# A change to a kernel

A Trainium2 kernel in raw Bass. Each change is traced through the code before it is run; then its result is given, and at the end why.

## The inputs

From the reference program:

~~~python
kernel_name = 'mk_flamingo_gated_d1_seqx_r2_7b05c7'
~~~

The reference program's inputs, by name, type and shape:

~~~text
x: float32 [4, 2048, 512]
ctx_1024: float32 [4, 154, 512]
g_xattn: float32 [1]
g_ffn: float32 [1]
L0_xattn_Wq: float32 [512, 512]
L0_xattn_bq: float32 [512]
L0_xattn_Wkv: float32 [1024, 512]
L0_xattn_bkv: float32 [1024]
L0_xattn_Wo: float32 [512, 512]
L0_xattn_bo: float32 [512]
L0_ffn_w1: float32 [2048, 512]
L0_ffn_b1: float32 [2048]
L0_ffn_w2: float32 [512, 2048]
L0_ffn_b2: float32 [512]
~~~

## The kernel

This version passes the check below. Parts that the changes do not touch are left out, as marked.

~~~python
from contextlib import ExitStack
import concourse.bass as bass
from concourse import mybir
F32 = mybir.dt.float32
F16 = mybir.dt.float16
F8 = mybir.dt.float8e4
U32 = mybir.dt.uint32
ALU = mybir.AluOpType
ACT = mybir.ActivationFunctionType
AX = mybir.AxisListType
ABSMAX = bass.bass_isa.ReduceOp.absmax
P = 128
C = 512
KT = C // P
NH, DH = 16, 32
GH = P // DH
HID = 2048
HT = HID // P
TILES = 4
CHUNK = TILES * P
DMA = 16
STACK = 3
HALF_COLS = CHUNK // 2
PASSES = ((0, 0), (0, 1), (1, 0))
XS = 256.0
LN_EPS = 1e-5
TINY = 1e-30
PROB_LOG = 4.1588830833596715
SHIFT = 2.0 ** 14
Q_LOG, K_LOG = 10, 12
W_LOG = 13
PERIOD = 28
XLOAD_AT = [-40, -38, -36, -34]
LN1_STAT_AT = [-33, -30, -27, -24]
LN1_APPLY_AT = [-32, -29, -26, -23]
XSPLIT_AT = [-31, -28, -25, -22]
XTURN_AT = [-30, -27, -24, -21]
Q_AT = [-12, -10, -8, -6]
STACK_OUT_AT = [-8, -4]
STACK_IN_AT = [-7, -3]
MAX_AT = [-10, -9, -8, -7, -6, -5, -4, -3, -2, -1, 2, 3, 4, 5, 10, 11]
SHIFT_AT = [-3, 11]
KBLK_AT = [-15]
KST_AT = [-16, -2]
VBLK_AT = [-24]
LEFT_AT = [0, 7, 14, 21]
MAIN_AT = [7 * m + 1 + h for m in range(KT) for h in range(GH)]
LEFT_AWAY_AT = [2, 9, 16, 23]
LEFT_BACK_AT = [3, 10, 17, 24]
VALUE_AT = [7, 14, 21, 28]
NORMAL_AT = [7, 8, 14, 15, 21, 22, 28, 29]
SPLIT_Y_AT = [9, 16, 23, 30]
RELOAD_AT = [28, 29, 30, 31]
RESID_AT = [30, 31, 32, 33]
O_AT = [33, 34, 35, 36]
LN2_AT = [34, 35, 36, 37]
X2TURN_AT = [35, 36, 37, 38]
HIDDEN_AT = [41, 42, 43, 45, 47, 49, 51, 52, 53, 54, 55, 56, 57, 58, 59, 60]
FFN_AT = [65, 66, 67, 68]
STORE_AT = [66, 67, 68, 69]
FIRST, LAST = -12, 70
MAX_OWN = {0: [-12, -11, -10, -9, -8, -7, -6, -5, -4, -3, -2, -1, 0, 1, 2, 3], 1: [18, 19, 20, 21, 22, 23, 24, 25, 27, 29, 30, 30, 33, 34, 38, 39]}
SHIFT_OWN = {0: [-4, 4], 1: [26, 42]}
LN1_STAT_OWN = {1: [-1, 1, 3, 5]}
LN1_APPLY_OWN = {1: [1, 4, 6, 7]}
XSPLIT_OWN = {1: [3, 7, 11, 11]}
XTURN_OWN = {1: [5, 10, 15, 15]}
Q_OWN = {1: [16, 17, 21, 27]}
STACK_OUT_OWN = {1: [19, 27]}
STACK_IN_OWN = {1: [21, 31]}
SPLIT_Y_OWN = {0: [12, 16, 25, 30]}
RELOAD_OWN = {0: [19, 23, 25, 28]}
RESID_OWN = {0: [27, 32, 33, 35]}
O_OWN = {0: [33, 35, 36, 37]}
LN2_OWN = {0: [35, 36, 37, 38]}
X2TURN_OWN = {0: [36, 39, 39, 39]}
KV_STEPS = {4: [-4, -4, -3, -2], 5: [-1, 1, 1, 2], 6: [3, 5, 5, 6], 7: [5, 5, 6, 7], 8: [8, 8, 9, 9], 9: [9, 10, 10, 11], 10: [11, 12, 12, 12], 11: [14, 15, 15, 16], 12: [18, 19, 19, 19]}
Q_STEPS = {2: [-12, -11, -10, -9], 3: [-8, -7, -6, -5]}
KSTACK_AT = {0: -12, 1: -11, 2: -10, 3: -9, 4: -8, 5: -7, 6: -6, 7: -5}
KEYS_OUT_AT = {0: 21}
GATE_AT = {0: -4}
BIAS_AT = {0: -3}
W1_SUM = {1: -9, 2: -7, 3: -2}
WQ_HI = {0: -8}
WQ_LO = {0: -1}
W_FOLD = {0: 1}
WO_HI = {0: 15}
WO_LO = {0: 18}
W1_HI = {0: 11, 1: 20, 2: 24, 3: 30}
W1_LO = {0: 13, 1: 26, 2: 26, 3: 38}
W2_LOAD = {0: 27, 1: 47, 2: 49, 3: 53}
W2_PART = {0: 43, 1: 49, 2: 52, 3: 56}
def build(nc, x, ctx_t, g_xattn, g_ffn, wq_t, bq, wk_t, bk, wv_t, bv, wo_t, bo, w1_t, b1, w2_t, b2, out):
    NB, NK = ctx_t.shape[2], ctx_t.shape[3]
    NCH = x.shape[0] // CHUNK
    CPB = NCH // NB
    LEFT = NK - P
    KW = P + DH
    HALF = NB // 2 * NK
    HK = 2 * NK
    x_dram = x.rearrange("(n p) d -> n p d", p=P)
    out_dram = out.rearrange("(n p) d -> n p d", p=P)
    with ExitStack() as es:
        def sb(name, shape, dt):
            return es.enter_context(nc.sbuf_tensor(name, shape, dt))
        def sem(name):
            return es.enter_context(nc.semaphore(name))
        w1 = sb("w1", [P, 4, 2, KT, C], F16)
        w2 = sb("w2", [P, HT, C], F8)
        wq = sb("wq", [P, 2, KT, C], F16)
        wo = sb("wo", [P, 2, KT, C], F16)
        kst = sb("kst", [P, 2, KT, NB * NK], F16)
        kcat = sb("kcat", [P, NH, KW], F16)
        kblk = sb("kblk", [P, KT, GH * NK], F16)
        vmain = sb("vmain", [P, NB, 2, C], F16)
        vleft = sb("vleft", [P, 2, C], F16)
        ones = sb("ones", [P, DH], F16)
        vstack = sb("vstack", [P, 2, C], F16)
        ones_stack = sb("ones_stack", [P, DH], F16)
        pstack = sb("pstack", [P, GH, CHUNK], F16)
        qstack = sb("qstack", [P, NH, CHUNK], F16)
        qparts = sb("qparts", [P, 2, KT, CHUNK], F16)
        resid = sb("resid", [P, 2, TILES, C], F32)
        xin = sb("xin", [P, TILES, C], F32)
        x16 = sb("x16", [P, 2, 2, C], F16)
        xT = sb("xT", [P, 2, KT, CHUNK], F16)
        late_a = sb("late_a", [P, 2048], F32)
        late_b = sb("late_b", [P, 2048], F32)
        pmain = sb("pmain", [P, GH, 2, CHUNK], F16)
        pleft = sb("pleft", [P, 2, CHUNK], F16)
        p32 = sb("p32", [P, 2, CHUNK], F32)
        y32 = sb("y32", [P, CHUNK], F32)
        yT = sb("yT", [P, 2, KT, CHUNK], F16)
        xn2 = sb("xn2", [P, C], F32)
        x2_16 = sb("x2_16", [P, 2, 2, C], F16)
        ffn16 = sb("ffn16", [P, C], F16)
        q32 = sb("q32", [P, CHUNK], F32)
        gbo = sb("gbo", [P, C], F32)
        bq2 = sb("bq2", [P, C], F16)
        smax = sb("smax", [P, 2, 2 * GH, TILES], F32)
        neg16 = sb("neg16", [P, 32], F16)
        negT = sb("negT", [P, 2, 32], F16)
        bns = sb("bns", [P, 2, 6], F32)
        mv1 = sb("mv1", [P, TILES, 2], F32)
        mv2 = sb("mv2", [P, TILES, 2], F32)
        rs1 = sb("rs1", [P, TILES, 2], F32)
        rs2 = sb("rs2", [P, TILES, 2], F32)
        minus_half = sb("minus_half", [P, 1], F32)
        prob_log = sb("prob_log", [P, 1], F32)
        bias_in = sb("bias_in", [P, 12], F32)
        b1_sb = sb("b1_sb", [P, HT], F32)
        gates = sb("gates", [P, 2], F32)
        bias_s = sb("bias_s", [P, 8], F32)
        mag = sb("mag", [P, 32], F32)
        fold_a = sb("fold_a", [P, 32], F32)
        fold_b = sb("fold_b", [P, 8], F32)
        sums = sb("sums", [P, 32], F32)
        amax = sb("amax", [P, 32], F32)
        pw = sb("pw", [P, 8], F32)
        rp = sb("rp", [P, 8], F32)
        ident = sb("ident", [P, P], F32)
        ident16 = sb("ident16", [P, P], F16)
        sc = sb("sc", [P, 16], F32)
        wsc = sb("wsc", [P, 4, 2], F32)
        q_rows = nc.dram_tensor("q_rows", (2, 2, P, 2, CHUNK), F16).ap()
        k_rows = nc.dram_tensor("k_rows", (2, P, KT, NB * NK), F16).ap()
        left_rows = nc.dram_tensor("left_rows", (2, P, 2, CHUNK), F16).ap()
        x2T = late_a[:].bitcast(F16).rearrange("p (a k t) -> p a k t", a=2, k=KT)
        hT = late_b[:].bitcast(F8).rearrange("p (j t) -> p j t", j=HT)
        resid_stage = [resid[:, n].rearrange("p t n -> p (t n)") for n in range(2)]
        w2_raw = w2[:].rearrange("p j n -> p (j n)").bitcast(F32)
        wq_raw = yT[:].rearrange("p a k t -> p (a k t)").bitcast(F32)
        wo_raw = resid_stage[1]
        w1_stage = [resid_stage[0], late_a[:], late_b[:], w2_raw]
        w2_stage = resid_stage[1]
        w1_flat = w1[:].rearrange("p q a k n -> p (q a k n)").bitcast(F32)
        WKV, CTX = KT * C, KT * NB * NK
        wk_raw, wv_raw = w1_flat[:, 0:WKV], w1_flat[:, WKV:2 * WKV]
        ctx_raw = w1_flat[:, 2 * WKV:2 * WKV + CTX]
        ctx_left = w1_flat[:, 2 * WKV + CTX:2 * WKV + CTX + KT * NB * LEFT]
        xT_raw = xT[:].rearrange("p a k t -> p (a k t)").bitcast(F32).rearrange("p (k t) -> p k t", k=KT)
        kv_stage = x2_16[:].rearrange("p t a n -> p (t a n)").bitcast(F32)
        bv32 = xn2[:]
        b2_raw = x16[:, 1].rearrange("p a n -> p (a n)").bitcast(F32)
        def bank(name):
            return es.enter_context(nc.psum_tensor(name, [P, 512], F32))
        m_ps = es.enter_context(nc.psum_tensor("m_ps", [P, 2, 512], F32))
        s_ps = [bank("s_ps0"), bank("s_ps1")]
        d_ps = bank("d_ps")
        y_ps = bank("y_ps")
        ring = [bank("ring0"), bank("ring1")]
        score_view = m_ps[:, :, 0:HK].rearrange("p a (h k) -> p a h k", h=2)
        x_in = [sem(f"x_in{t}") for t in range(TILES)]
        resid_in = [sem(f"resid_in{t}") for t in range(TILES)]
        stored = [sem(f"stored{t}") for t in range(TILES)]
        stack_in = [sem("stack_in0"), sem("stack_in1")]
        stack_out = [sem("stack_out0"), sem("stack_out1")]
        keys_out = sem("keys_out")
        shift_in = [sem("shift_in0"), sem("shift_in1")]
        xt_in = [sem("xt_in0"), sem("xt_in1")]
        x2t_in = [sem("x2t_in0"), sem("x2t_in1")]
        kblk_in, vstack_in = sem("kblk_in"), sem("vstack_in")
        left_away, left_back = sem("left_away"), sem("left_back")
        kcat_in = [sem("kcat_in0"), sem("kcat_in1")]
        ln1_bn, ln1_stats, ln1_var, ln1_rs, ln1_done = (sem("ln1_" + n) for n in ("bn", "stats", "var", "rs", "done"))
        ln2_bn, ln2_stats, ln2_var, ln2_rs, ln2_done = (sem("ln2_" + n) for n in ("bn", "stats", "var", "rs", "done"))
        x_hi_done, x_split = sem("x_hi_done"), sem("x_split")
        x2_hi_done, x2_split = sem("x2_hi_done"), sem("x2_split")
        q_done, q_moved, q_hi, q_lo = sem("q_done"), sem("q_moved"), sem("q_hi"), sem("q_lo")
        scored, maxed, negated, shifted = sem("scored"), sem("maxed"), sem("negated"), sem("shifted")
        lifted, exped, prob_lo = sem("lifted"), sem("exped"), sem("prob_lo")
        den_done, inverted = sem("den_done"), sem("inverted")
        valued, y_scaled, y_hi_done, y_lo_done = sem("valued"), sem("y_scaled"), sem("y_hi_done"), sem("y_lo_done")
        o_done, o_moved, resid_ready = sem("o_done"), sem("o_moved"), sem("resid_ready")
        hid_done, hid_moved = sem("hid_done"), sem("hid_moved")
        ffn_done, ffn_moved, out_ready = sem("ffn_done"), sem("ffn_moved"), sem("out_ready")
        w_in = {n: sem("in_" + n) for n in ("bias", "bv", "gates", "small", "ctx", "wq", "wk", "wv", "wo")}
        w1_in = [sem(f"w1_in{n}") for n in range(4)]
        w2_in = sem("w2_in")
        cleared, row_set, ident_zero = sem("cleared"), sem("row_set"), sem("ident_zero")
        kblk_set, kstacked, kcat_set, bias_set = sem("kblk_set"), sem("kstacked"), sem("kcat_set"), sem("bias_set")
        chain = sem("chain")
        ident_done, turned, turn_moved = sem("ident_done"), sem("turned"), sem("turn_moved")
        scaled, gate_done, left_ready, wq_hi, wq_ready = (
            sem("scaled"), sem("gate_done"), sem("left_ready"), sem("wq_hi"), sem("wq_ready"))
        kv_done, kv_moved, kv_hi, kv_lo = sem("kv_done"), sem("kv_moved"), sem("kv_hi"), sem("kv_lo")
        summed = sem("summed")
        wo_hi_done, wo_ready, w1_hi, w1_ready, w2_ready = (
            sem("wo_hi_done"), sem("wo_ready"), sem("w1_hi"), sem("w1_ready"), sem("w2_ready"))
        KV_JOBS = ([("k", m, 0) for m in range(KT)] + [("left", 0, 0), ("v", 0, 0)]
                   + [("k", m, 1) for m in range(KT)] + [("v", b, 0) for b in range(1, NB)])
        EARLY = KT + 2
        W1_ORDER = sorted(W1_HI, key=W1_HI.get)
        def run(stage_fn, at, b, own={}):
            for c, beats in own.items():
                for k, beat in enumerate(beats):
                    if beat == b:
                        stage_fn(c, k)
            for k, r in enumerate(at):
                c, rest = divmod(b - r, PERIOD)
                if rest == 0 and 0 <= c < NCH and c not in own:
                    stage_fn(c, k)
        def once(stage_fn, at, b):
            for n, beat in at.items():
                if beat == b:
                    stage_fn(n)
        def steps_of(table, stage_fn, b):
            for n, beats in table.items():
                for k, beat in enumerate(beats):
                    if beat == b:
                        stage_fn(n, k)
        def run_batch(stage_fn, at, b):
            for k, r in enumerate(at):
                c, rest = divmod(b - r, PERIOD)
                if rest == 0 and 0 < c < NCH and c % CPB == 0:
                    stage_fn(c // CPB, k)
        turn_bank = [s_ps[0][:], s_ps[1][:], m_ps[:, 0, :], m_ps[:, 1, :]]
        first_bank = {("kv", 0, 0): y_ps, ("kv", 0, 1): d_ps, ("q", 0, 0): s_ps[0], ("q", 0, 1): s_ps[1]}
        stack_bank = [y_ps, d_ps]
        ring_jobs = [("kv", 0, 2), ("kv", 0, 3), ("q", 0, 2), ("q", 0, 3)]
        for beat in range(FIRST, (NCH - 1) * PERIOD + LAST):
            steps_of(KV_STEPS, lambda n, k: ring_jobs.append(("kv", 0, n)) if k == 0 else None, beat)
            for kind, at, own in (("q", Q_AT, Q_OWN), ("o", O_AT, O_OWN), ("h", HIDDEN_AT, {}),
                                  ("f", FFN_AT, {})):
                run(lambda c, k: ring_jobs.append((kind, c, k)) if (kind, c) != ("q", 0) else None, at, beat, own)
        ring_place = {job: n for n, job in enumerate(ring_jobs)}
        def ring_bank(kind, c, k):
            if (kind, c, k) in first_bank:
                return first_bank[kind, c, k]
            return ring[ring_place[kind, c, k] % 2]
        def group(c, m):
            return c * KT + m
        def unit(c, m, u):
            return group(c, m) * (GH + 1) + u
        def q_stage(c, m):
            if c:
                return q32[:]
            return (p32[:, 0, :], p32[:, 1, :], q32[:], y32[:])[m]
        def kv32(n):
            return kv_stage[:, n % 2 * C:(n % 2 + 1) * C]
        def kv_parts(n):
            kind, m, h = KV_JOBS[n]
            if kind == "k":
                return [kst[:, a, m, h * HALF:(h + 1) * HALF] for a in range(2)], P, HALF
            if kind == "v":
                return [vmain[:, m, a, :] for a in range(2)], P, C
            return [vleft[0:NB * LEFT, a, :] for a in range(2)], NB * LEFT, C
        block = es.enter_context(nc.Block())
        @block.sync
        def _(sp):
            def x_load(c, t):
                if c == 1:
                    sp.wait_ge(turned, t + 1)
                elif c:
                    sp.wait_ge(x_split, (c - 2) * TILES + t + 1)
                sp.dma_start(xin[:, t, :], x_dram[c * TILES + t]).then_inc(x_in[t], DMA)
            def turn_x(c, t):
                if t == 0:
                    sp.wait_ge(q_done, c * KT)
                for part, split in enumerate((x_hi_done, x_split)):
                    sp.wait_ge(split, (c - 1) * TILES + t + 1)
                    sp.dma_start_transpose(xT[:, part, :, t * P:t * P + P], x16[:, t % 2, part, :]
                                           ).then_inc(xt_in[t % 2], DMA)
            def turn_x2(c, t):
                if t == 0 and c:
                    sp.wait_ge(hid_done, c * HT)
                if t == 0 and c == 0:
                    sp.wait_ge(w1_ready, W1_ORDER.index(1) + 1)
                for part, split in enumerate((x2_hi_done, x2_split)):
                    sp.wait_ge(split, c * TILES + t + 1)
                    sp.dma_start_transpose(x2T[:, part, :, t * P:t * P + P], x2_16[:, t % 2, part, :]
                                           ).then_inc(x2t_in[t % 2], DMA)
            def lifted_before(c, pair):
                if c:
                    sp.wait_ge(lifted, unit(c - 1, 2 * pair + 2, 0))
            def q_out(c, pair):
                sp.wait_ge(q_lo, c * KT + 2 * pair + 2)
                sp.dma_start(q_rows[pair].rearrange("a p m n -> p a m n"), qparts[:, :, 2 * pair:2 * pair + 2, :]
                             ).then_inc(stack_out[pair], DMA)
            def q_in(c, pair):
                sp.wait_ge(stack_out[pair], (c + 1) * DMA)
                lifted_before(c, pair)
                rows = q_rows[pair].rearrange("a (g d) m n -> a d m g n", g=GH)
                for r in range(STACK):
                    for m in range(2):
                        sp.dma_start(qstack[DH * r:DH * r + DH, 8 * pair + GH * m:8 * pair + GH * m + GH, :],
                                     rows[r // 2, :, m]).then_inc(stack_in[pair], DMA)
            def shift_row(c, pair):
                sp.wait_ge(shifted, 2 * c + pair + 1)
                lifted_before(c, pair)
                row = qstack[96:97, 8 * pair:8 * pair + 8, :].rearrange("o h (t a i) -> o a (h t) i", t=TILES, a=4)
                for a in range(4):
                    sp.dma_start(row[:, a], negT[32 * a:32 * a + 32, pair, :]).then_inc(shift_in[pair], DMA)
            def keys_diagonal(b, k):
                sp.wait_ge(scored, b * CPB * 16)
                if b == 2:
                    sp.wait_ge(kv_lo, EARLY + KT)
                for h in range(GH):
                    sp.dma_start(kblk[DH * h:DH * h + DH, :, h * NK:(h + 1) * NK],
                                 kst[DH * h:DH * h + DH, 0, :, b * NK:(b + 1) * NK]).then_inc(kblk_in, DMA)
            def keys_out_all(n):
                sp.wait_ge(kv_lo, EARLY + KT)
                sp.dma_start(k_rows.rearrange("a p m k -> p a m k"), kst[:]).then_inc(keys_out, DMA)
            def keys_stacked(b, pair):
                sp.wait_ge(keys_out, DMA)
                lifted_before(b * CPB, pair)
                rows = k_rows.rearrange("a (g d) m k -> a d m g k", g=GH)
                for r in range(STACK):
                    for m in range(2):
                        sp.dma_start(kcat[DH * r:DH * r + DH, 8 * pair + GH * m:8 * pair + GH * m + GH, 0:NK],
                                     rows[r % 2, :, 2 * pair + m, :, b * NK:(b + 1) * NK]).then_inc(kcat_in[pair], DMA)
            def values_stacked(b, k):
                if b > 1:
                    sp.wait_ge(valued, (b - 1) * CPB * KT)
                if b == 0:
                    sp.wait_ge(kv_lo, KT + 1)
                for r in range(STACK):
                    sp.dma_start(vstack[DH * r:DH * r + LEFT, b % 2, :], vleft[LEFT * b:LEFT * b + LEFT, r // 2, :]
                                 ).then_inc(vstack_in, DMA)
            def left_out(c, m):
                g = group(c, m)
                sp.wait_ge(prob_lo, unit(c, m, 0) + 1)
                if g >= 2:
                    sp.wait_ge(left_back, (g - 1) * STACK * DMA)
                sp.dma_start(left_rows[g % 2], pleft[:]).then_inc(left_away, DMA)
            def left_in(c, m):
                g = group(c, m)
                sp.wait_ge(left_away, (g + 1) * DMA)
                if g:
                    sp.wait_ge(valued, g)
                rows = left_rows[g % 2].rearrange("(h k) a n -> a k h n", h=GH)
                for r in range(STACK):
                    sp.dma_start(pstack[DH * r:DH * r + DH], rows[r % 2]).then_inc(left_back, DMA)
            def reload(c, t):
                if c >= 2:
                    sp.wait_ge(stored[t], (c - 1) * DMA)
                elif t == 0 and c:
                    sp.wait_ge(w2_ready, 4)
                elif t == 0:
                    sp.wait_ge(w1_ready, W1_ORDER.index(0) + 1)
                sp.dma_start(resid[:, c % 2, t, :], x_dram[c * TILES + t]).then_inc(resid_in[t], DMA)
            def store(c, t):
                sp.wait_ge(out_ready, c * TILES + t + 1)
                sp.dma_start(out_dram[c * TILES + t], resid[:, c % 2, t, :]).then_inc(stored[t], DMA)
            def w1_load(n):
                sp.dma_start(w1_stage[n], w1_t[:, n].rearrange("p k n -> p (k n)")).then_inc(w1_in[n], DMA)
            def w2_load(n):
                if n:
                    sp.wait_ge(w2_ready, n)
                else:
                    sp.wait_ge(wo_ready, 1)
                sp.dma_start(w2_stage, w2_t[:, 4 * n:4 * n + 4].rearrange("p k n -> p (k n)")).then_inc(w2_in, DMA)
# ... lines 393 to 415 left out
            q_in(0, 0)
            for beat in range(FIRST, (NCH - 1) * PERIOD + LAST):
                if beat == KV_STEPS[4][3]:
                    values_stacked(0, 0)
# ... lines 420 to 433 left out
                run_batch(keys_stacked, KST_AT, beat)
                run(store, STORE_AT, beat)
                once(w2_load, W2_LOAD, beat)
            for t in range(TILES):
                sp.wait_ge(stored[t], NCH * DMA)
        @block.tensor
        def _(pe):
            def product(dst, lhs, rhs, n_k):
                for k in range(n_k):
                    for p, (a, b) in enumerate(PASSES):
                        last = pe.matmul(dst, lhs(a, k), rhs(b, k), start=(k == 0 and p == 0),
                                         stop=(k == n_k - 1 and p == 2))
                return last
            def ring_free(kind, c, k):
                if (kind, c, k) in first_bank or ring_place[kind, c, k] < 2:
                    return
                place = ring_place[kind, c, k]
                before, c0, k0 = ring_jobs[place - 2]
                if before == "q":
                    pe.wait_ge(q_moved, c0 * KT + k0 + 1)
                elif before == "o":
                    pe.wait_ge(o_moved, c0 * TILES + k0 + 1)
                elif before == "h":
                    pe.wait_ge(hid_moved, c0 * HT + k0 + 1)
                elif before == "f":
                    pe.wait_ge(ffn_moved, c0 * TILES + k0 + 1)
                else:
                    pe.wait_ge(kv_moved, k0 + 1)
            def turn(t):
                if t == 0:
                    pe.wait_ge(ident_done, 1)
                pe.wait_ge(ln1_done, t + 1)
                for k in range(KT):
                    last = pe.transpose(turn_bank[t][:, k * P:k * P + P], xin[:, t, k * P:k * P + P], ident[:])
                last.then_inc(turned, 1)
            def keys_values(n, k):
                kind, m, h = KV_JOBS[n]
                if k == 0:
                    if n == 0:
                        pe.wait_ge(w_in["ctx"], DMA)
                        pe.wait_ge(w_in["wk"], DMA)
                    if n == KT:
                        pe.wait_ge(w_in["wv"], DMA)
                        pe.wait_ge(left_ready, 1)
                    ring_free("kv", 0, n)
                dst = ring_bank("kv", 0, n)
                if kind == "k":
                    cols = k * NB * NK + h * HALF
                    last = pe.matmul(dst[:, 0:HALF], wk_raw[:, k * C + m * P:k * C + m * P + P],
                                     ctx_raw[:, cols:cols + HALF], start=(k == 0), stop=(k == KT - 1))
                elif kind == "v":
                    cols = k * NB * NK + m * NK
                    last = pe.matmul(dst[:], ctx_raw[:, cols:cols + P], wv_raw[:, k * C:k * C + C],
                                     start=(k == 0), stop=(k == KT - 1))
                else:
                    last = pe.matmul(dst[0:NB * LEFT, :], ctx_left[:, k * NB * LEFT:(k + 1) * NB * LEFT],
                                     wv_raw[:, k * C:k * C + C], start=(k == 0), stop=(k == KT - 1))
                if k == KT - 1:
                    last.then_inc(kv_done, 1)
            def first_query(m, k):
                if m == 0 and k == 0:
                    pe.wait_ge(w_in["wq"], DMA)
                    pe.wait_ge(turn_moved, TILES)
                if k == 0:
                    ring_free("q", 0, m)
                last = pe.matmul(ring_bank("q", 0, m)[:], wq_raw[:, k * C + m * P:k * C + m * P + P],
                                 xT_raw[:, k, :], start=(k == 0), stop=(k == KT - 1))
                if k == KT - 1:
                    last.then_inc(q_done, 1)
            def stack_keys(n):
                pair, g = divmod(n, GH)
                if n == 0:
                    pe.wait_ge(row_set, 3)
                    pe.wait_ge(cleared, 1)
                if g == 0:
                    pe.wait_ge(kv_lo, 2 * pair + 2)
                if n >= 2:
                    pe.wait_ge(kcat_set, n - 1)
                for r in range(STACK):
                    last = pe.matmul(stack_bank[n % 2][DH * r:DH * r + DH, 0:HK], ident16[:, DH * g:DH * g + DH],
                                     kst[:, r % 2, 2 * pair:2 * pair + 2, 0:NK], start=True, stop=True)
                last.then_inc(kstacked, 1)
            def query(c, m):
                ring_free("q", c, m)
                if m == 0:
                    for landed in xt_in:
                        pe.wait_ge(landed, c * TILES * DMA)
                if m == 0 and c == 1:
                    pe.wait_ge(wq_ready, 1)
                product(ring_bank("q", c, m)[:], lambda a, k: wq[:, a, k, m * P:m * P + P],
                        lambda b, k: xT[:, b, k, :], KT).then_inc(q_done, 1)
            def rank(c, u):
                m, t = divmod(u, TILES)
                pe.wait_ge(q_hi, c * KT + m + 1)
                if c + u:
                    pe.wait_ge(maxed, c * 16 + u)
                else:
                    pe.wait_ge(turn_moved, TILES)
                if u == 0 and c < CPB:
                    pe.wait_ge(kblk_set, GH)
                elif u == 0:
                    pe.wait_ge(kblk_in, c // CPB * GH * DMA)
                for half in range(2):
                    last = pe.matmul(m_ps[:, half, 0:HK], qparts[:, 0, m, t * P:t * P + P],
                                     kblk[:, m, half * HK:(half + 1) * HK], start=True, stop=True)
                last.then_inc(scored, 1)
            def lift_ready(c, m, u):
                n = unit(c, m, u)
                if n >= 2:
                    pe.wait_ge(exped, n - 1)
                else:
                    pe.wait_ge(q_moved, n + 1)
                if m % 2 == 0 and u == 0:
                    pe.wait_ge(stack_in[m // 2], (c + 1) * 2 * STACK * DMA)
                    pe.wait_ge(shift_in[m // 2], (c + 1) * 4 * DMA)
                    if c < CPB:
                        pe.wait_ge(kcat_set, (m // 2 + 1) * GH)
                    else:
                        pe.wait_ge(kcat_in[m // 2], c // CPB * 2 * STACK * DMA)
            def lift_left(c, m):
                lift_ready(c, m, 0)
                dst = s_ps[unit(c, m, 0) % 2]
                for h in range(GH):
                    last = pe.matmul(dst[DH * h:DH * h + DH, :], kcat[0:97, GH * m + h, P:KW],
                                     qstack[0:97, GH * m + h, :], start=True, stop=True)
                last.then_inc(lifted, 1)
            def lift_main(c, k):
                m, h = divmod(k, GH)
                lift_ready(c, m, 1 + h)
                pe.matmul(s_ps[unit(c, m, 1 + h) % 2][:], kcat[0:97, GH * m + h, 0:P],
                          qstack[0:97, GH * m + h, :], start=True, stop=True).then_inc(lifted, 1)
            def value(c, m):
                g, b = group(c, m), c // CPB
                pe.wait_ge(prob_lo, unit(c, m, GH) + 1)
                if g:
                    pe.wait_ge(inverted, 2 * g)
                if m == 0:
                    pe.wait_ge(vstack_in, (b + 1) * STACK * DMA)
                    pe.wait_ge(kv_lo, EARLY if b == 0 else len(KV_JOBS))
                if g == 0:
                    pe.wait_ge(kcat_set, 2 * GH)
                    pe.wait_ge(cleared, 1)
                pe.wait_ge(left_back, (g + 1) * STACK * DMA)
                for part in range(2):
                    for h in range(GH):
                        pe.matmul(d_ps[DH * h:DH * h + DH, :], ones[:], pmain[:, h, part, :],
                                  start=(part == 0), stop=False)
                for h in range(GH):
                    last = pe.matmul(d_ps[DH * h:DH * h + DH, :], ones_stack[0:96, :], pstack[0:96, h, :],
                                     start=False, stop=True)
                last.then_inc(den_done, 1)
                if g:
                    pe.wait_ge(y_scaled, 2 * g)
                for p, (a, q) in enumerate(PASSES):
                    for h in range(GH):
                        head = GH * m + h
                        pe.matmul(y_ps[DH * h:DH * h + DH, :], vmain[:, b, a, DH * head:DH * head + DH],
                                  pmain[:, h, q, :], start=(p == 0), stop=False)
                for h in range(GH):
                    head = GH * m + h
                    last = pe.matmul(y_ps[DH * h:DH * h + DH, :], vstack[0:96, b % 2, DH * head:DH * head + DH],
                                     pstack[0:96, h, :], start=False, stop=True)
                last.then_inc(valued, 1)
            def project(c, t):
                if t == 0:
                    pe.wait_ge(y_lo_done, (c + 1) * KT)
                    if c == 0:
                        pe.wait_ge(wo_ready, 1)
                ring_free("o", c, t)
                product(ring_bank("o", c, t)[:], lambda a, k: yT[:, a, k, t * P:t * P + P],
                        lambda b, k: wo[:, b, k, :], KT).then_inc(o_done, 1)
            def hidden(c, j):
                if j == 0:
                    for landed in x2t_in:
                        pe.wait_ge(landed, (c + 1) * TILES * DMA)
                if c == 0 and j % 4 == 0:
                    pe.wait_ge(w1_ready, W1_ORDER.index(j // 4) + 1)
                ring_free("h", c, j)
                product(ring_bank("h", c, j)[:], lambda a, k: w1[:, j // 4, a, k, j % 4 * P:j % 4 * P + P],
                        lambda b, k: x2T[:, b, k, :], KT).then_inc(hid_done, 1)
            def ffn_out(c, t):
                if t == 0:
                    pe.wait_ge(hid_moved, (c + 1) * HT)
                    if c == 0:
                        pe.wait_ge(w2_ready, 4)
                ring_free("f", c, t)
                for j in range(HT):
                    last = pe.matmul(ring_bank("f", c, t)[:], hT[:, j, t * P:t * P + P], w2[:, j, :],
                                     start=(j == 0), stop=(j == HT - 1))
                last.then_inc(ffn_done, 1)
            for t in range(TILES):
                turn(t)
            for n in range(KT):
                for k in range(KT):
                    keys_values(n, k)
            for m in range(2):
                for k in range(KT):
                    first_query(m, k)
            for beat in range(FIRST, (NCH - 1) * PERIOD + LAST):
                run(lift_left, LEFT_AT, beat)
                run(value, VALUE_AT, beat)
                run(lift_main, MAIN_AT, beat)
                run(rank, MAX_AT, beat, MAX_OWN)
                once(stack_keys, KSTACK_AT, beat)
                steps_of(Q_STEPS, first_query, beat)
                steps_of(KV_STEPS, keys_values, beat)
                run(lambda c, m: query(c, m) if c else None, Q_AT, beat, Q_OWN)
                run(project, O_AT, beat, O_OWN)
                run(hidden, HIDDEN_AT, beat)
                run(ffn_out, FFN_AT, beat)
        @block.scalar
        def _(act):
            def flat(ap):
                return ap.rearrange("p k n -> p (k n)")
            def keys_values(n):
                act.wait_ge(kv_moved, n + 1)
                parts, rows, cols = kv_parts(n)
                nc.scalar.copy(parts[0], kv32(n)[0:rows, 0:cols]).then_inc(kv_hi, 1)
            def move_turned(t):
                act.wait_ge(turned, t + 1)
                nc.scalar.copy(xT_raw[:, :, t * P:t * P + P], turn_bank[t].rearrange("p (k t) -> p k t", k=KT)
                               ).then_inc(turn_moved, 1)
            def wq_hi_part(n):
                act.wait_ge(scaled, 1)
                nc.scalar.activation(flat(wq[:, 0]), wq_raw, ACT.Identity, scale=sc[:, 2:3]).then_inc(wq_hi, 1)
            def magnitudes(n):
                act.wait_ge(w_in["wo"] if n == 4 else w1_in[n], DMA)
                if n < 4:
                    act.wait_ge(summed, n + 1)
                nc.scalar.activation(flat(wo[:, 1]), wo_raw if n == 4 else w1_stage[n], ACT.Abs,
                                     accum_out=sums[:, n:n + 1]).then_inc(summed, 1)
            def w1_hi_part(n):
                act.wait_ge(scaled, 2)
                act.wait_ge(kv_done, len(KV_JOBS) if n else EARLY + KT)
                nc.scalar.activation(flat(w1[:, n, 0]), w1_stage[n], ACT.Identity, scale=wsc[:, n, 0:1]
                                     ).then_inc(w1_hi, 1)
            def stack_keys(n):
                pair, g = divmod(n, GH)
                act.wait_ge(kstacked, n + 1)
                nc.scalar.copy(kcat[0:96, 8 * pair + g:8 * pair + 8:GH, 0:NK],
                               stack_bank[n % 2][0:96, 0:HK].rearrange("p (h k) -> p h k", h=2)).then_inc(kcat_set, 1)
            def gate(n):
                act.wait_ge(w_in["gates"], 2 * DMA)
                nc.scalar.activation(sc[:, 8:10], gates[:], ACT.Tanh).then_inc(gate_done, 1)
            def w2_part(n):
                act.wait_ge(w2_in, (n + 1) * DMA)
                if n == 0:
                    act.wait_ge(w1_ready, 4)
                nc.scalar.activation(w2[:, 4 * n:4 * n + 4, :].rearrange("p k n -> p (k n)"),
                                     w2_stage, ACT.Copy, saturate=False).then_inc(w2_ready, 1)
            def wo_hi(n):
                act.wait_ge(scaled, 2)
                nc.scalar.activation(flat(wo[:, 0]), wo_raw, ACT.Identity, scale=sc[:, 10:11]).then_inc(wo_hi_done, 1)
            def exps(c, m, u, dst):
                n = unit(c, m, u)
                act.wait_ge(lifted, n + 1)
                nc.scalar.activation(dst, s_ps[n % 2][:], ACT.Exp, bias=prob_log[:, 0:1], scale=sc[:, 7:8])
                if n >= 2:
                    act.wait_ge(prob_lo, n - 1)
                nc.scalar.activation(p32[:, n % 2, :], s_ps[n % 2][:], ACT.Exp, bias=prob_log[:, 0:1],
                                     scale=sc[:, 7:8]).then_inc(exped, 1)
            def exp_left(c, m):
                if group(c, m):
                    act.wait_ge(left_away, group(c, m) * DMA)
                exps(c, m, 0, pleft[:, 0, :])
            def exp_main(c, k):
                m, h = divmod(k, GH)
                if group(c, m):
                    act.wait_ge(valued, group(c, m))
                exps(c, m, 1 + h, pmain[:, h, 0, :])
            def relu(c, j):
                act.wait_ge(hid_done, c * HT + j + 1)
                if j == 0:
                    if c:
                        act.wait_ge(ffn_done, c * TILES)
                    else:
                        act.wait_ge(w1_ready, W1_ORDER.index(2) + 1)
                        act.wait_ge(w_in["small"], 3 * DMA)
                nc.scalar.activation(hT[:, j, :], ring_bank("h", c, j)[:], ACT.Relu, bias=b1_sb[:, j:j + 1],
                                     scale=wsc[:, j // 4, 1:2], saturate=False).then_inc(hid_moved, 1)
            def x_hi(c, t):
                act.wait_ge(ln1_done, c * TILES + t + 1)
                if (c - 1) * 2 + t // 2:
                    act.wait_ge(xt_in[t % 2], ((c - 1) * 2 + t // 2) * 2 * DMA)
                elif t == 1:
                    act.wait_ge(bias_set, 2)
                nc.scalar.copy(x16[:, t % 2, 0, :], xin[:, t, :]).then_inc(x_hi_done, 1)
            def x2_hi(c, t):
                act.wait_ge(ln2_done, c * TILES + t + 1)
                if c * 2 + t // 2:
                    act.wait_ge(x2t_in[t % 2], (c * 2 + t // 2) * 2 * DMA)
                else:
                    act.wait_ge(kv_lo, len(KV_JOBS))
                nc.scalar.copy(x2_16[:, t % 2, 0, :], xn2[:]).then_inc(x2_hi_done, 1)
            def query_hi(c, m):
                act.wait_ge(q_moved, c * KT + m + 1)
                if c:
                    act.wait_ge(scored, (c - 1) * 16 + 4 * m + 4)
                    act.wait_ge(stack_in[m // 2], c * 2 * STACK * DMA)
                nc.scalar.copy(qparts[:, 0, m, :], q_stage(c, m)).then_inc(q_hi, 1)
            def y_hi(c, m):
                act.wait_ge(y_scaled, 2 * group(c, m) + 2)
                if m == 0 and c:
                    act.wait_ge(o_done, c * TILES)
                elif m == 0:
                    act.wait_ge(wq_ready, 1)
                    act.wait_ge(q_done, KT)
                nc.scalar.copy(yT[:, 0, m, :], y32[:]).then_inc(y_hi_done, 1)
            act.wait_ge(row_set, 2)
            nc.scalar.activation(kcat[96:97, :, 0:NK], minus_half[96:97, 0:1].to_broadcast([1, NH, NK]), ACT.Copy,
                                 scale=-2.0 * SHIFT).then_inc(row_set, 1)
            for t in range(TILES):
                move_turned(t)
            act.wait_ge(cleared, 1)
            magnitudes(4)
            magnitudes(0)
            for n in range(KT):
                keys_values(n)
            for m in range(2):
                query_hi(0, m)
            for beat in range(FIRST, (NCH - 1) * PERIOD + LAST):
                run(exp_left, LEFT_AT, beat)
                run(exp_main, MAIN_AT, beat)
                run(y_hi, SPLIT_Y_AT, beat, SPLIT_Y_OWN)
                run(x2_hi, LN2_AT, beat, LN2_OWN)
                steps_of(KV_STEPS, lambda n, k: keys_values(n) if k == KT - 1 else None, beat - 1)
                run(lambda c, m: query_hi(c, m) if c else None, Q_AT, beat, Q_OWN)
                run(relu, HIDDEN_AT, beat)
                run(lambda c, t: x_hi(c, t) if c else None, XSPLIT_AT, beat, XSPLIT_OWN)
                once(stack_keys, KSTACK_AT, beat)
                steps_of(Q_STEPS, lambda m, k: query_hi(0, m) if k == KT - 1 else None, beat - 1)
                once(wq_hi_part, WQ_HI, beat)
                once(gate, GATE_AT, beat)
                once(magnitudes, W1_SUM, beat)
                once(wo_hi, WO_HI, beat)
                once(w1_hi_part, W1_HI, beat)
                once(w2_part, W2_PART, beat)
        @block.vector
        def _(dve):
            steps = [0]
            def link(ins):
                steps[0] += 1
                ins.then_inc(chain, 1)
                dve.wait_ge(chain, steps[0])
            def magnitude(col, src):
                link(nc.vector.tensor_reduce(mag[:, col:col + 1], src, AX.X, ALU.max, apply_absolute_value=True))
            def fold(columns):
                link(nc.vector.transpose(fold_a[:], columns[:]))
                link(nc.vector.tensor_reduce(fold_b[:, 0:1], fold_a[:], AX.X, ALU.max))
                for q in range(1, GH):
                    last = nc.vector.tensor_copy(fold_b[0:DH, q:q + 1], fold_b[DH * q:DH * q + DH, 0:1])
                link(last)
                link(nc.vector.tensor_reduce(fold_b[0:DH, 4:5], fold_b[0:DH, 0:GH], AX.X, ALU.max))
                for q in range(GH):
                    last = nc.vector.tensor_copy(fold_a[DH * q:DH * q + DH, :], fold_b[0:DH, 4:5].to_broadcast([DH, 32]))
                link(last)
                link(nc.vector.transpose(amax[:], fold_a[:]))
            def powers(dst, rdst, src):
                link(nc.vector.tensor_scalar(dst, src, TINY, None, ALU.max))
                link(nc.vector.tensor_scalar(dst.bitcast(U32), dst.bitcast(U32), 0x7F800000, None,
                                             ALU.bitwise_and))
                link(nc.vector.reciprocal(rdst, dst))
            def lo_of(src, hi, dst, scale, hi_sem, n, done):
                dve.wait_ge(hi_sem, n)
                nc.vector.scalar_tensor_tensor(dst, src, scale, hi, ALU.mult, ALU.subtract).then_inc(done, 1)
            def flat(ap):
                return ap.rearrange("p k n -> p (k n)")
            def first_scales():
                nc.vector.tensor_copy(amax[:, 12:13], amax[:, 0:1])
                link(nc.vector.tensor_tensor(amax[:, 8:10], amax[:, 2:6:3], amax[:, 3:7:3], ALU.max))
                link(nc.vector.tensor_tensor(amax[:, 1:2], amax[:, 1:2], amax[:, 8:9], ALU.mult))
                link(nc.vector.scalar_tensor_tensor(amax[:, 13:15], amax[:, 0:2], float(C), amax[:, 4:10:5],
                                                    ALU.mult, ALU.add))
                powers(pw[:, 0:3], rp[:, 0:3], amax[:, 12:15])
                nc.vector.tensor_scalar(sc[:, 3:4], rp[:, 2:3], 2.0 ** K_LOG, None, ALU.mult)
                nc.vector.tensor_scalar(sc[:, 2:3], rp[:, 0:1], 2.0 ** 7, None, ALU.mult)
                nc.vector.scalar_tensor_tensor(sc[:, 6:7], rp[:, 1:2], 2.0 ** (Q_LOG - 7) / XS, pw[:, 0:1],
                                               ALU.mult, ALU.mult)
                nc.vector.scalar_tensor_tensor(sc[:, 7:8], pw[:, 1:2], 2.0 ** (-Q_LOG - K_LOG) * DH ** -0.5,
                                               pw[:, 2:3], ALU.mult, ALU.mult)
                nc.vector.tensor_scalar(sc[:, 5:6], rp[:, 1:2], 2.0 ** Q_LOG / XS, None, ALU.mult)
                link(nc.vector.tensor_scalar(sc[:, 4:5], rp[:, 1:2], 2.0 ** Q_LOG, None, ALU.mult))
                nc.vector.tensor_scalar(bias_s[:, 4:8], bias_in[:, 4:8], sc[:, 3:4], None, ALU.mult)
                nc.vector.tensor_scalar(bias_s[:, 0:4], bias_in[:, 0:4], sc[:, 4:5], None, ALU.mult
                                        ).then_inc(scaled, 1)
                dve.wait_ge(scaled, 1)
            def value_bias(n):
                dve.wait_ge(w_in["bv"], DMA)
                link(nc.vector.tensor_scalar(bv32, bv32, sc[:, 3:4], None, ALU.mult))
            def first_blocks():
                dve.wait_ge(kv_hi, KT)
                dve.wait_ge(cleared, 1)
                for h in range(GH):
                    nc.vector.tensor_copy(kblk[DH * h:DH * h + DH, :, h * NK:(h + 1) * NK],
                                          kst[DH * h:DH * h + DH, 0, :, 0:NK]).then_inc(kblk_set, 1)
# ... lines 829 to 852 left out
            def wq_lo(n):
                lo_of(wq_raw, flat(wq[:, 0]), flat(wq[:, 1]), sc[:, 2:3], wq_hi, 1, wq_ready)
            def wo_lo(n):
                lo_of(wo_raw, flat(wo[:, 0]), flat(wo[:, 1]), sc[:, 10:11], wo_hi_done, 1, wo_ready)
            def w1_lo_part(n):
                lo_of(w1_stage[n], flat(w1[:, n, 0]), flat(w1[:, n, 1]), wsc[:, n, 0:1],
                      w1_hi, W1_ORDER.index(n) + 1, w1_ready)
            def row_max(c, u):
                m, t = divmod(u, TILES)
                dve.wait_ge(scored, c * 16 + u + 1)
                heads = slice(m % 2 * GH, m % 2 * GH + GH)
                nc.vector.tensor_reduce(smax[:, m // 2, heads, t].rearrange("p (a h) -> p a h", a=2), score_view,
                                        AX.X, ALU.max).then_inc(maxed, 1)
# ... lines 866 to 874 left out
            def normalise(c, k):
                m, half = divmod(k, 2)
                g, cols = group(c, m), slice(half * HALF_COLS, (half + 1) * HALF_COLS)
                if half == 0:
# ... lines 879 to 881 left out
                    else:
                        dve.wait_ge(q_lo, KT)
                nc.vector.reciprocal(y32[:, cols], d_ps[:, cols]).then_inc(inverted, 1)
                dve.wait_ge(inverted, 2 * g + half + 1)
                dve.wait_ge(valued, g + 1)
                nc.vector.tensor_tensor(y32[:, cols], y_ps[:, cols], y32[:, cols], ALU.mult).then_inc(y_scaled, 1)
# ... lines 888 to 896 left out
            def query_out(c, m):
                dve.wait_ge(q_done, c * KT + m + 1)
                if c:
                    dve.wait_ge(q_lo, c * KT + m)
                nc.vector.tensor_scalar(q_stage(c, m), ring_bank("q", c, m)[:], sc[:, 6:7] if c else sc[:, 5:6],
                                        bias_s[:, m:m + 1], ALU.mult, ALU.add).then_inc(q_moved, 1)
            def statistics(src, n, mv, own, done, count):
                if count > 1:
                    dve.wait_ge(done, count - 1)
                nc.vector.bn_stats(bns[:, n, :], src).then_inc(own, 1)
                dve.wait_ge(own, count)
                nc.vector.bn_aggr(mv, bns[:, n, :]).then_inc(done, 1)
            def ln1_stat(c, t):
                dve.wait_ge(x_in[t], (c + 1) * DMA)
                statistics(xin[:, t, :], 0, mv1[:, t, :], ln1_bn, ln1_stats, c * TILES + t + 1)
            def ln1_apply(c, t):
                dve.wait_ge(ln1_rs, c * TILES + t + 1)
                nc.vector.tensor_scalar(xin[:, t, :], xin[:, t, :], mv1[:, t, 0:1], rs1[:, t, 1:2],
                                        ALU.subtract, ALU.mult).then_inc(ln1_done, 1)
            def residual(c, t):
                dve.wait_ge(o_done, c * TILES + t + 1)
                dve.wait_ge(resid_ready, c * TILES + t + 1)
                tile_ = resid[:, c % 2, t, :]
                nc.vector.scalar_tensor_tensor(tile_, ring_bank("o", c, t)[:], sc[:, 11:12], tile_, ALU.mult, ALU.add
                                               ).then_inc(o_moved, 1)
                dve.wait_ge(o_moved, c * TILES + t + 1)
                statistics(tile_, 1, mv2[:, t, :], ln2_bn, ln2_stats, c * TILES + t + 1)
            def ln2_apply(c, t):
                dve.wait_ge(ln2_rs, c * TILES + t + 1)
                if c + t:
                    dve.wait_ge(x2_split, c * TILES + t)
                nc.vector.tensor_scalar(xn2[:], resid[:, c % 2, t, :], mv2[:, t, 0:1], rs2[:, t, 1:2],
                                        ALU.subtract, ALU.mult).then_inc(ln2_done, 1)
# ... lines 930 to 947 left out
            link(nc.vector.tensor_reduce(mag[:, 4:7], bias_in[:].rearrange("p (n k) -> p n k", n=3), AX.X, ALU.max,
                                         apply_absolute_value=True))
            fold(mag)
            first_scales()
# ... lines 952 to 955 left out
            query_out(0, 1)
            for beat in range(FIRST, (NCH - 1) * PERIOD + LAST):
                run(row_max, MAX_AT, beat, MAX_OWN)
                run(shift, SHIFT_AT, beat, SHIFT_OWN)
# ... lines 960 to 974 left out
        def _(pool):
            def keys_values(n):
                pool.wait_ge(kv_hi, n + 1)
                parts, rows, cols = kv_parts(n)
                nc.gpsimd.tensor_tensor(parts[1], kv32(n)[0:rows, 0:cols], parts[0], ALU.subtract).then_inc(kv_lo, 1)
            def probs(c, m, u, part):
                n = unit(c, m, u)
                pool.wait_ge(exped, n + 1)
                nc.gpsimd.tensor_tensor(part[:, 1, :], p32[:, n % 2, :], part[:, 0, :], ALU.subtract
                                        ).then_inc(prob_lo, 1)
            def probs_left(c, m):
                probs(c, m, 0, pleft[:])
            def probs_main(c, k):
                m, h = divmod(k, GH)
                probs(c, m, 1 + h, pmain[:, h])
            def query_lo(c, m):
                pool.wait_ge(q_hi, c * KT + m + 1)
                nc.gpsimd.tensor_tensor(qparts[:, 1, m, :], q_stage(c, m), qparts[:, 0, m, :], ALU.subtract
                                        ).then_inc(q_lo, 1)
            def y_lo(c, m):
                pool.wait_ge(y_hi_done, group(c, m) + 1)
                nc.gpsimd.tensor_tensor(yT[:, 1, m, :], y32[:], yT[:, 0, m, :], ALU.subtract).then_inc(y_lo_done, 1)
            def x_lo(c, t):
                pool.wait_ge(x_hi_done, (c - 1) * TILES + t + 1)
                nc.gpsimd.tensor_tensor(x16[:, t % 2, 1, :], xin[:, t, :], x16[:, t % 2, 0, :], ALU.subtract
                                        ).then_inc(x_split, 1)
            def x2_lo(c, t):
                pool.wait_ge(x2_hi_done, c * TILES + t + 1)
                nc.gpsimd.tensor_tensor(x2_16[:, t % 2, 1, :], xn2[:], x2_16[:, t % 2, 0, :], ALU.subtract
                                        ).then_inc(x2_split, 1)
            def add_bias(c, t):
                pool.wait_ge(resid_in[t], (c + 1) * DMA)
                tile_ = resid[:, c % 2, t, :]
                nc.gpsimd.tensor_tensor(tile_, tile_, gbo[:], ALU.add).then_inc(resid_ready, 1)
            def inverse_deviation(mv, rs, own, done, count):
                nc.gpsimd.tensor_scalar(rs[:, 0:1], mv[:, 1:2], LN_EPS, XS ** -2, ALU.add, ALU.mult
                                        ).then_inc(own, 1)
                pool.wait_ge(own, count)
                nc.gpsimd.tensor_tensor(rs[:, 1:2], rs[:, 0:1], minus_half[:], ALU.pow).then_inc(done, 1)
            def ln1_inverse(c, t):
                pool.wait_ge(ln1_stats, c * TILES + t + 1)
                inverse_deviation(mv1[:, t, :], rs1[:, t, :], ln1_var, ln1_rs, c * TILES + t + 1)
            def ln2_inverse(c, t):
                pool.wait_ge(ln2_stats, c * TILES + t + 1)
                inverse_deviation(mv2[:, t, :], rs2[:, t, :], ln2_var, ln2_rs, c * TILES + t + 1)
            def late_biases(n):
                pool.wait_ge(w_in["small"], 3 * DMA)
                pool.wait_ge(gate_done, 1)
                nc.gpsimd.tensor_scalar(gbo[:], gbo[:], sc[:, 8:9], None, ALU.mult).then_inc(bias_set, 1)
                nc.gpsimd.tensor_copy(bq2[:], b2_raw).then_inc(bias_set, 1)
# ... lines 1025 to 1033 left out
            pool.wait_ge(ident_done, 1)
            nc.gpsimd.tensor_copy(ident16[:], ident[:])
            pool.wait_ge(w_in["ctx"], DMA)
            nc.gpsimd.tensor_copy(ctx_left.rearrange("p (k b n) -> p k b n", k=KT, b=NB),
# ... lines 1038 to 1042 left out
            for m in range(2):
                query_lo(0, m)
            for beat in range(FIRST, (NCH - 1) * PERIOD + LAST):
                run(probs_left, LEFT_AT, beat)
                run(probs_main, MAIN_AT, beat)
# ... lines 1048 to 1057 left out
def kernel(x, ctx_1024, g_xattn, g_ffn, L0_xattn_Wq, L0_xattn_bq, L0_xattn_Wkv, L0_xattn_bkv, L0_xattn_Wo,
# ... lines 1059 to 1062 left out
    def by_rows(w):
        w = np.asarray(w).T
        return np.ascontiguousarray(w.reshape(-1, P, w.shape[1]).transpose(1, 0, 2))
    def by_feature(b):
        return np.ascontiguousarray(np.asarray(b).reshape(-1, P).T)
    x = np.asarray(x)
    B, S, D = x.shape
# ... lines 1070 to 1089 left out
    args = {n: nc.dram_tensor("in_" + n, a.shape, mybir.dt.from_np(a.dtype), kind="ExternalInput").ap()
            for n, a in arrays.items()}
    out = nc.dram_tensor("out_x", (B * S, D), F32, kind="ExternalOutput").ap()
    build(nc, out=out, **args)
    r = run_bass_kernel_spmd(nc, [{"in_" + n: a for n, a in arrays.items()}], core_ids=[0])
    return r.results[0]["out_x"].reshape(B, S, D)
~~~

## The check

Each version is built for the chip and then run in the instruction-level simulator with its race detector on. The run must end, and the outputs must be finite and agree with the reference within bounds. A version can fail by a data race, a semaphore race, a deadlock, NaN or inf, wrong values, a read of memory that it has not written, or a refusal by the build. The simulator fills memory that was never written with NaN and refuses most reads of bytes that still belong to an earlier tile. The race detector takes semaphore waits and drains, with what follows from them, as order. Queue order serves between TensorE's matmuls and transposes, except in the row-tile case below; on another engine it does not order a compute instruction's write after an earlier compute instruction's read, whatever the distance. It also counts as data races, when nothing orders them, two engines on one PSUM bank and 32-partition quadrant, reads included; two matmuls from different row tiles of one tiling mode into one bank and quadrant; and two Pool instructions in which different Q7 cores both read or both write the same 16 partitions, the cores being counted from each operand's start partition. A wait on an engine's compute instruction covers its earlier compute instructions. Most reads of SBUF or PSUM bytes last written under another tensor's name are refused, padding included.

## Change 1, to the kernel above

~~~diff
--- before.py
+++ after.py
@@ -78,6 +78,7 @@
 Q_STEPS = {2: [-12, -11, -10, -9], 3: [-8, -7, -6, -5]}
 KSTACK_AT = {0: -12, 1: -11, 2: -10, 3: -9, 4: -8, 5: -7, 6: -6, 7: -5}
 KEYS_OUT_AT = {0: 21}
+BUSY_AT = {1: 35, 3: 22, 24: 12, 25: 12, 27: 8, 29: 20, 30: 15, 33: 30, 38: 45, 41: 75}
 GATE_AT = {0: -4}
 BIAS_AT = {0: -3}
 W1_SUM = {1: -9, 2: -7, 3: -2}
@@ -621,6 +622,9 @@
                     last = pe.matmul(ring_bank("f", c, t)[:], hT[:, j, t * P:t * P + P], w2[:, j, :],
                                      start=(j == 0), stop=(j == HT - 1))
                 last.then_inc(ffn_done, 1)
+            def keep_busy(beat):
+                for n in range(BUSY_AT.get(beat, 0)):
+                    pe.matmul(m_ps[:, 0, HK:HK + P], ident16[:], ident16[:], start=True, stop=True)
             for t in range(TILES):
                 turn(t)
             for n in range(KT):
@@ -633,6 +637,7 @@
                 run(lift_left, LEFT_AT, beat)
                 run(value, VALUE_AT, beat)
                 run(lift_main, MAIN_AT, beat)
+                keep_busy(beat)
                 run(rank, MAX_AT, beat, MAX_OWN)
                 once(stack_keys, KSTACK_AT, beat)
                 steps_of(Q_STEPS, first_query, beat)
~~~

### Trace

1. The diff, in order.
   - Hunk 1 adds the table `BUSY_AT`, which maps ten absolute beats to matmul counts, for example `1: 35` and `41: 75`.
   - Hunk 2 adds `keep_busy(beat)` on TensorE. It writes `m_ps[:, 0, HK:HK + P]`, reads `ident16` as both operands, and has no wait and no increment.
   - Hunk 3 calls it in the TensorE beat loop after `lift_main` and before `rank`.

2. Do the shapes fit? `left_in` reads `rows = left_rows[g % 2].rearrange("(h k) a n -> a k h n", h=GH)`, so k is 32. `kcat` holds `KW = P + DH` columns, and the tail `LEFT = NK - P` lands in `vstack` blocks spaced 32 rows apart. `LEFT` is therefore at most 32, `NK` at most 160 and `HK` at most 320. `HK + P` is at most 448, inside the 512 fp32 columns of bank half 0. The operands are fp16 `[128, 128]` in SBUF and the output is fp32 in PSUM. All of it is legal.

3. Is `ident16` written before beat 1? GpSimd runs `nc.gpsimd.tensor_copy(ident16[:], ident[:])` after `ident_done`. `stack_keys(0)` at beat -12 reads it behind `pe.wait_ge(row_set, 3)` and `pe.wait_ge(cleared, 1)`. Some of the GpSimd lines that raise these are left out, so the link from those waits to the copy is only partly visible. No fault shows here.

4. Can `start=True` damage the scores? The Trainium skill's PSUM page says that it clears written-bits over the bank, not data. Each `rank` matmul has `start=True, stop=True`, so no open accumulation loses a partial sum. The columns from `HK` on are outside `score_view = m_ps[:, :, 0:HK]`, so values are not overwritten.

5. Who else uses that bank? `row_max` on VectorE reads `score_view`, which spans both halves of `m_ps` on all 128 partitions, then increments `maxed`. `rank` guards its write with `pe.wait_ge(maxed, c * 16 + u)`. `keep_busy` has no such guard and comes ahead of that wait within the beat. Is the preceding `row_max` finished by some other wait?

6. First trip, beat 1. `MAX_OWN[0]` runs -12 to 3, so `rank(0, 12)` is issued at beat 0 and `rank(0, 13)` at beat 1.
   - After `rank(0, 12)` in beat 0: `KSTACK_AT` ends at -5, `Q_STEPS` at -5, and `KV_STEPS[5]` has -1, 1, 1, 2. Nothing runs at 0. `Q_OWN[1]` starts at 16, and `O_OWN` at 33.
   - In beat 1 before `keep_busy`: no `lift_left` and no `value`. `lift_main(0, 0)` has unit 1, so `lift_ready` waits only `q_moved >= 2`, and u = 1 skips the stack waits.
   - `query_out(0, 1)` raised that count before VectorE's beat loop, so it cannot follow `row_max(0, 12)`.
   Then 35 matmuls write bank half 0. The wait `maxed >= 13` stands after them, inside `rank(0, 13)`.

7. `row_max(0, 12)` starts after `scored >= 13`, which comes from `rank(0, 12)` itself. The 35 matmuls follow that rank on TensorE with one lift matmul between. Nothing orders the VectorE read against those writes. The PSUM page counts collisions by bank and quadrant, so the disjoint columns do not help.

8. Middle trips. Beat 3 follows `rank(0, 14)` of beat 2. TensorE's intervening waits there are `lift_ready` for units 2 and 3, on `exped`, and `ring_free` for `KV_STEPS[5]` has already run. `exped` comes from ScalarE on lifts, not from `maxed`. Beat 24 follows `rank(1, 5)` of beat 23, and `lift_main(0, 14)` again waits on `exped`. No wait on that `row_max` appears directly.

9. Beat 38 differs: the last rank before it is u = 13 at beat 34, and `project` at 35 to 37 waits in `ring_free` on VectorE moves, which may cover that read. The VectorE loop order is partly left out. Last trip, beat 41: `rank(1, 15)` is issued at beat 39, and nothing on TensorE runs at beat 40 or before `keep_busy(41)`. Its `row_max` is unordered too.

10. Could the matmuls clash among themselves or with other ranks? They share the queue and the full-array tile with `rank`, so TensorE order serves. There are no new waits or increments, hence no deadlock or semaphore race.

11. Weighing: the missing order against `row_max` at beat 1 holds on every schedule and is met first, recurring at beat 41. Scores and outputs would otherwise stay correct. The forecast is a data race by PSUM bank conflict between TensorE's busy write and VectorE's maximum.

Verdict before the run: it fails with a data race (chance of passing: 4 in 100).

### Result

The version failed with a data race.

~~~text
PsumBankConflict: PSUM bank conflict (core 0): DVE READ(m_ps) and the earlier PE WRITE(m_ps) both use PSUM bank 0, partitions 0-31, and nothing orders them: the earlier instruction is PE instruction #128 and engine DVE is only synchronized with PE instructions through #107.
Prior Instruction I-2267 :  PE Matmult out=[dt.float32@m_ps_set+308:[[1024, 128], [1, 128]]] in=[dt.float16@ident16_set:[[128, 128], [1, 128]], dt.float16@ident16_set:[[128, 128], [1, 128]]] start_tensor_calc=True stop_tensor_calc=True tile_size=(128, 128) tile_position=(0, 0) 
Current Instruction I-15817 : DVE TensorReduce wait:S[scored]>=13 out=[dt.float32@smax_set+48:[[64, 128], [4, 4]]] in=[dt.float32@m_ps_set:[[1024, 128], [512, 2], [154, 2], [1, 154]]] op=AluOpType.max axis=AxisListType.X  update:S[maxed]++1
~~~

## Trying a fix

Steps 6 and 7 found it: the `TensorReduce` waiting `scored>=13` is `row_max(0, 12)`, and the prior `Matmult` at `m_ps_set+308` (`HK` = 308) is beat 1's `keep_busy`. `keep_busy` must wait on `maxed` for every rank already issued, at all ten beats, beat 41 included.

~~~diff
--- before.py
+++ after.py
@@ -624,4 +624,6 @@
                 last.then_inc(ffn_done, 1)
             def keep_busy(beat):
+                if beat in BUSY_AT:
+                    pe.wait_ge(maxed, sum(r < beat for own in MAX_OWN.values() for r in own))
                 for n in range(BUSY_AT.get(beat, 0)):
                     pe.matmul(m_ps[:, 0, HK:HK + P], ident16[:], ident16[:], start=True, stop=True)
~~~

The counts are 13, 15, 22, 23, 24, 25, 26, 28, 30 and 32. The first nine equal the wait of the `rank` that follows in the same beat, so they add no cycle. At beat 41 the count 32 needs `row_max(1, 15)` of beat 39, whose rank is already issued. Uncounted increments need ranks issued after the wait, so no semaphore race is expected. The left-out VectorE lines before beat 39 are the remaining risk, a small one. Chance of passing: 94 in 100.

The patched version passed the check.

The run passed, in the simulator and not on a chip, so the `maxed` wait closes every unordered read of `m_ps` there. It does not show which later beats needed it. The patch cures the fault and keeps all ten busy bursts, but they can no longer overlap the pending maximum. Nine bursts could instead sit inside `rank` after its own wait, leaving a separate wait for beat 41.

## Why change 1 failed

The deciding rule, that two engines must not touch one bank and 32-partition quadrant without an order between them, stands in the check and in the Trainium skill's PSUM page. In the passing kernel `pe.wait_ge(maxed, c * 16 + u)` protected each `rank` write but the first, which waits for `turn_moved`.

A chip would be at risk too: that page measured `PSUM_COLLISION` and wrong read data when such accesses overlap, even at disjoint columns.

The trace in hindsight. The forecast was right, and steps 6 and 7 decided it.

Step 8 is false in "intervening waits there are `lift_ready` for units 2 and 3". `lift_main(0, 1)`, unit 2, is issued in beat 2 before `rank(0, 14)`, so only unit 3's wait falls between that rank and beat 3's busy work. The conclusion there is unaffected.

Step 3 rested on left-out GpSimd lines, and step 9 left beat 38 open. The pass of the unchanged kernel settles step 3, since `stack_keys(0)` reads `ident16` behind those waits and the busy matmuls follow it on TensorE. The runs do not settle step 9: the message says nothing of the later beats, 41 included, and the patched version waits for `maxed` at all of them.

To carry over. When matmuls are put into a PSUM bank that another engine reads or writes, look for an order between the two accesses, direct or through other waits, by bank and 32-partition quadrant, since unused columns of the same bank give no protection.
